# A change to a kernel

A Trainium2 kernel in raw Bass. Each change is traced through the code before it is run; then its result is given, and at the end why.

## The inputs

From the reference program:

~~~python
kernel_name = 'mk_gnn_preln_d2_gnn_r32_a006a5'
~~~

The reference program's inputs, by name, type and shape:

~~~text
x: float32 [3125, 64]
src: int32 [103125]
dst: int32 [103125]
edge_attr_32: float32 [103125, 32]
L0_gnn_W_att: float32 [4, 64, 64]
L0_gnn_a_src: float32 [4, 64]
L0_gnn_a_dst: float32 [4, 64]
L0_gnn_W_g: float32 [64, 64]
L0_gnn_b_g: float32 [64]
L0_gnn_W_w: float32 [128, 64]
L0_gnn_b_w: float32 [64]
L1_gnn_W1: float32 [5, 64, 128]
L1_gnn_b1: float32 [5, 128]
L1_gnn_W2: float32 [5, 128, 64]
L1_gnn_b2: float32 [5, 64]
L1_gnn_We1: float32 [5, 32, 64]
L1_gnn_be1: float32 [5, 64]
L1_gnn_We2: float32 [5, 64, 64]
L1_gnn_be2: float32 [5, 64]
L1_gnn_res_w: float32 [5]
L1_gnn_dot_scale: float32 [5]
L1_gnn_ln_g: float32 [5, 64]
L1_gnn_ln_b: float32 [5, 64]
~~~

## The kernel

This version passes the check below. Parts that the changes do not touch are left out, as marked.

~~~python
from contextlib import ExitStack
import numpy as np
import concourse.bass as bass
from concourse import mybir
from concourse.alu_op_type import AluOpType as ALU
ACT = mybir.ActivationFunctionType
AX = mybir.AxisListType
F32 = mybir.dt.float32
BF16 = mybir.dt.bfloat16
F16 = mybir.dt.float16
I32 = mybir.dt.int32
P = 128
N, F, E, ED = 3125, 64, 103125, 32
H, L = 4, 5
F2 = 2 * F
K = 8
SL = 4
T = -(-E // (P * K)) * K
EP = P * T
CH = T // K
LOOPS = CH // SL - 1
# ... lines 22 to 34 stand in the diff
W1R = F + H
W2R = 2 * F + 1
WH = F + 1
WG = F + H * WH
# ... lines 39 to 42 left out
LEAK = 0.1
EPS = 1e-5
C_W1 = 0
# ... lines 46 to 59 stand in the diff
    def done(self, ins):
        self.n += 1
        ins.then_inc(self.sem, 1)
        return self.n
    def wait(self, n):
        self.eng.wait_ge(self.sem, self.base + n)
    def then(self, ins):
        self.wait(self.done(ins))
def build(nc, x, src, dst, attr, W_att, a_src, a_dst, W_g, b_g, W_w, b_w, W1, b1, W2, b2, We1, be1, We2, be2,
          res_w, dot_scale, ln_g, ln_b, out):
    ctx = ExitStack()
    with ctx:
        def sb(name, shape, dt=F32):
            return ctx.enter_context(nc.sbuf_tensor(name, shape, dt))
        def sem(name):
            return ctx.enter_context(nc.semaphore(name))
# ... lines 76 to 82 stand in the diff
        tableh = dram("tableh", (N, F))
        rows1 = dram("rows1", (EP + 1, F))
        rows2 = dram("rows2", (EP + 1, WG))
# ... lines 86 to 88 left out
        src_i = sb("src_i", [P, T], I32)
        dst_i = sb("dst_i", [P, T], I32)
        dst_f = sb("dst_f", [P, T])
# ... lines 92 to 98 left out
        es_w = sb("es_w", [P, T, H])
        arena = sb("arena", [P, NJ * WG + 4 * K * WG])
# ... lines 101 to 104 left out
        sm_a = union[:, 0:T * H].rearrange("p (t h) -> p t h", h=H)
        sm_b = union[:, T * H:2 * T * H].rearrange("p (t h) -> p t h", h=H)
# ... lines 107 to 119 stand in the diff
        be_tmp = flat4[:, L * F:L * F + L * F // 2].bitcast(BF16).rearrange("p (l f) -> p l f", l=L)
        be_parts = sb("be_parts", [96, L, F], BF16)
# ... lines 122 to 126 left out
        attr_c = cross_flat[:, 4 * P:8 * P].rearrange("p (b d) -> p b d", b=2)
        gring = sb("gring", [P, SL * K * W2R])
        pack = es_w[:, :, :].rearrange("p t h -> p (t h)")[:, 0:L * CW].rearrange("p (l c) -> p l c", l=L)
        gather1 = gring[:, 0:SL * K * W1R].rearrange("p (s k w) -> p s k w", s=SL, k=K)
        gather2 = gring[:, :].rearrange("p (s k w) -> p s k w", s=SL, k=K)
        gatherg = gring[:, 0:SL * K * F].rearrange("p (s k w) -> p s k w", s=SL, k=K)
        stage = arena[:, NJ * WG:]
        msg2 = stage[:, 0:2 * K * WG].rearrange("p (b k w) -> p b k w", b=2, k=K)
        run2 = stage[:, 2 * K * WG:].rearrange("p (b k w) -> p b k w", b=2, k=K)
        t1 = stage[0:NQ, 0:NJ * W1R].rearrange("q (j w) -> q j w", w=W1R)
        t2 = stage[0:NQ, NJ * W1R:NJ * (W1R + W2R)].rearrange("q (j w) -> q j w", w=W2R)
        t_floats = NJ * (W1R + W2R)
# ... lines 139 to 159 stand in the diff
        run_t = by_lane[:, :].rearrange("p (b f k) -> p b f k", b=2, k=K)
# ... lines 161 to 167 left out
        ident = sb("ident", [P, P])
        below = sb("below", [P, P])
        above = sb("above", [P, P])
# ... lines 171 to 176 stand in the diff
        agg = sb("agg", [NQ, NJ, F])
# ... lines 178 to 192 left out
        pen_m = sb("pen_m", [P, 2, P])
# ... lines 194 to 209 left out
        psum = ctx.enter_context(nc.psum_tensor("psum", [P, 8, 512], F32))
# ... lines 211 to 238 left out
        cur_n_ready, cur_ready, z_sb = sem("cur_n_ready"), sem("cur_ready"), sem("z_sb")
# ... lines 240 to 251 stand in the diff
        src_in = [sem(f"src_in{b}") for b in range(2)]
# ... lines 253 to 258 left out
        def chunk_rows(rows, c, width):
            return rows[0:EP, :].rearrange("(p t) w -> p t w", p=P)[:, bass.ds(c * K, K), 0:width]
        def uses(s, n=SL):
# ... lines 262 to 267 stand in the diff
            return 5 * n + 2
# ... lines 269 to 276 left out
        def _(sp):
            sp.dma_start(xin[:, :, :], x.rearrange("(q j) f -> q j f", j=NJ)).then_inc(x_in, 16)
# ... lines 279 to 283 left out
            for to, of in ((src_i, src), (dst_i, dst)):
                sp.dma_start(to[0:P - 1, :], of[0:(P - 1) * T].rearrange("(p t) -> p t", p=P - 1))\
                    .then_inc(edges_in, 16)
                sp.dma_start(to[P - 1:P, 0:LAST], of[(P - 1) * T:E].rearrange("(p t) -> p t", p=1))\
                    .then_inc(edges_in, 16)
# ... lines 289 to 296 stand in the diff
            sp.wait_ge(consts_set, 2)
# ... lines 298 to 300 left out
            for rows, width in ((rows1, F), (rows2, WG), (rowsg, F)):
                sp.dma_start(rows[EP:EP + 1, :], zeros[0:1, 0:width]).then_inc(ed_zeroed, 16)
            pad = T - LAST
            rows = 13
# ... lines 305 to 307 left out
            sp.dma_start(attr_last[0:LAST, :], attr[(P - 1) * T:E, :]).then_inc(attr_padded, 16)
# ... lines 309 to 317 left out
            sp.dma_start(b2_rows[:, :, :], b2.partition_broadcast(NQ)).then_inc(weights_in, 16)
            sp.dma_start(lnp[:, :, 0:F], ln_g.partition_broadcast(NQ)).then_inc(weights_in, 16)
            sp.dma_start(lnp[:, :, F:2 * F], ln_b.partition_broadcast(NQ)).then_inc(weights_in, 16)
# ... lines 321 to 326 stand in the diff
                if c >= 2:
                    sp.wait_ge(at_ps, c - 1)
                most = attr[0:(P - 1) * T, :].rearrange("(p t) d -> p t d", p=P - 1)[:, c * K:(c + 1) * K, :]
# ... lines 330 to 333 left out
            sp.wait_ge(ed_zeroed, 96)
# ... lines 335 to 346 stand in the diff
                    sp.wait_ge(t2h_ready, 1)
# ... lines 348 to 351 left out
            for c in range(CH):
                sp.wait_ge(gat_steps, (c + 3) * K)
                sp.dma_start(chunk_rows(rows2, c, WG), run2[:, c % 2, :, :]).then_inc(rows2_out[c % 2], 16)
            sp.wait_ge(pack_zero, 1)
# ... lines 356 to 368 stand in the diff
                    sp.dma_start(to, of).then_inc(pack_in, 16)
            def load_edges(l, c):
# ... lines 371 to 386 stand in the diff
                sp.dma_start(chunk_rows(rowsg, c, F), run1[:, n % SL, :, :]).then_inc(rowsg_out[n % SL], 16)
            def store_table(l):
# ... lines 389 to 397 stand in the diff
            store_table(0)
            for l in range(L):
# ... lines 400 to 408 left out
            sp.dma_start(out.rearrange("(q j) f -> q j f", j=NJ), xin[:, :, :]).then_inc(out_done, 16)
            sp.wait_ge(out_done, 16)
        @block.gpsimd
        def _(pool):
            def settle():
                pool.sem_inc(passed[0], 1)
# ... lines 415 to 420 stand in the diff
            pool.memset(above[:, :], 1.0).then_inc(consts_set, 1)
            pool.wait_ge(consts_set, 4)
            pool.affine_select(out=ident[:, :], in_=ident[:, :], compare_op=ALU.not_equal, fill=1.0, base=0,
# ... lines 424 to 446 left out
            def gather_chunk(c, s, table, ring, ready, cols):
                for k in range(cols):
                    pool.indirect_dma_start(ring[:, s, k, :], None, table,
                                            bass.IndirectOffsetOnAxis(ap=src_i[:, c * K + k:c * K + k + 1], axis=0))\
                        .then_inc(ready[s], 16)
# ... lines 452 to 487 left out
            for b in range(2):
                pool.wait_ge(rows2_out[b], 16 * uses(b, 2))
            settle()
            gather_nodes(rows2, agg2, agg_in)
            pool.memset(pack, 0.0).then_inc(pack_zero, 1)
            pool.memset(mask_x[:, :, :, 0:1], 0.0).then_inc(mask_x_zero, 1)
            for l in range(L):
                pool.wait_ge(table_out, (l + 1) * (NG * 16))
                settle()
                for c in range(CH):
                    n = l * CH + c
# ... lines 499 to 505 stand in the diff
                gather_nodes(rowsg, agg, agg_in)
        def es_group(act, copy, g):
# ... lines 508 to 512 left out
            copy(t1[:, grp(g), F:F + H], scores[:, :, 0:H]).then_inc(es_sb, 1)
            copy(ed_sb[:, grp(g), :], scores[:, :, H:2 * H]).then_inc(es_sb, 1)
        @block.scalar
        def _(act):
            copy = nc.scalar.copy
            def settle():
                act.sem_inc(passed[2], 1)
# ... lines 520 to 526 left out
            copy(wattT[:, :, :], psum[0:F, 0, 0:H * F].rearrange("p (h i) -> p h i", h=H)).then_inc(v_Tsb, 1)
            act.wait_ge(v_ps, 1)
            copy(vvec[:, :], psum[0:F, 1, 0:2 * H]).then_inc(v_sb, 1)
# ... lines 530 to 554 stand in the diff
            act.wait_ge(w_arg, 1)
            nc.scalar.activation(es_w[:, :, :], es_w[:, :, :], ACT.Exp).then_inc(w_ready, 1)
            def messages(c, s, n):
# ... lines 558 to 565 left out
                copy(msg2[:, s % 2, :, 0:F], gather2[:, s, :, 0:F]).then_inc(hopcopy, 1)
# ... lines 567 to 572 left out
            for j in range(NJ + 1):
                if j < NJ:
                    act.wait_ge(aT_ps, j + 1)
                    copy(aT[:, j % 2, 0:2, :], psum[:, 5, 0:2 * P].rearrange("p (c q) -> p c q", c=2)[:, :, 0:NQ])
                    copy(aT[0:F, j % 2, 2, :], psum[0:F, 5, 2 * P:2 * P + NQ]).then_inc(aT_sb, 1)
                if j:
                    act.wait_ge(catT_ps, j)
                    nc.scalar.activation(catT[:, :], psum[:, 6, 0:NQ], ACT.Identity, scale=cat_s[:, 0:1],
                                         bias=cat_s[:, 1:2]).then_inc(catT_sb, 1)
                if j >= GJ and j % GJ == 3:
                    act.wait_ge(ln_var, NG + j // GJ)
                    ln_sqrt(j // GJ - 1).then_inc(ln_std, 1)
# ... lines 585 to 596 stand in the diff
                     .rearrange("p (k n) -> p k n", n=P)[:, :, 0:NQ]).then_inc(xT_sb, 1)
            def biased(l, g):
                act.wait_ge(y_ps, l * NG + (g + 1))
                y = psum[:, 2:4, :].rearrange("p b n -> p (b n)")[:, 0:GJ * P]\
# ... lines 601 to 617 stand in the diff
                        act.wait_ge(edge_steps, run_done(n - 2))
                    of = mask[:, c * K + 1:(c + 1) * K].unsqueeze(1).to_broadcast([P, F, K - 1])
                    copy(mask_x[:, n % 2, :, 1:K], of).then_inc(mask_set, 1)
                def by_rows(c):
                    n = l * CH + c
                    s = n % SL
                    act.wait_ge(edge_steps, run_done(n))
                    if n >= SL:
# ... lines 626 to 636 stand in the diff
                if more:
                    act.wait_ge(e_ready, l * CH + CH)
# ... lines 639 to 653 left out
            act.wait_ge(pack_in, N_PACK * 16)
# ... lines 655 to 671 left out
        def _(pe):
            mm = nc.tensor.matmul
            def settle():
                pe.sem_inc(passed[1], 1)
            pe.wait_ge(consts_set, N_CONSTS)
            pe.wait_ge(att_in, 48)
            for h in range(H):
                ins = nc.tensor.transpose(psum[0:F, 0, h * F:(h + 1) * F], watt[:, h, :], ident[0:F, 0:F])
            ins.then_inc(v_T, 1)
            pe.wait_ge(v_Tsb, 1)
            for a in range(2):
                for h in range(H):
                    ins = mm(psum[0:F, 1, a * H + h:a * H + h + 1], wattT[:, h, :], avec[:, a, h:h + 1],
                             start=True, stop=True)
            ins.then_inc(v_ps, 1)
            def transpose_group(x_tile, bank, signal):
                for k in range(GJ):
                    ins = nc.tensor.transpose(psum[0:F, bank + k // 4, (k % 4) * P:(k % 4) * P + NQ],
                                              x_tile[:, k, :], ident[0:NQ, 0:NQ])
                ins.then_inc(signal, 1)
            pe.wait_ge(h0_ready, 1)
            transpose_group(t1[:, grp(0), 0:F], 2, h0_T)
            pe.wait_ge(v_sb, 1)
# ... lines 695 to 702 stand in the diff
                for k in range(GJ):
                    ins = mm(psum[0:NQ, 1, 64 + k * 2 * H:64 + (k + 1) * 2 * H], hT[:, k, :], vvec[:, :],
                             start=True, stop=True)
                ins.then_inc(es_ps, 1)
# ... lines 707 to 710 left out
            for a in range(2):
                ins = mm(psum[:, 0, a * P:(a + 1) * P], ones[:, :], diag[:, a, :], start=True, stop=True)
            ins.then_inc(bc_ready, 1)
            degree = psum[0:NQ, 7, 0:NJ]
            mm(degree, zero16[:, :], zero16[:, 0:NJ], start=True, stop=False)
            def degrees(c, s):
                pe.wait_ge(hot_ready, c + 1)
                settle()
                for k in range(K):
                    ins = mm(degree, hot_q[:, s % 2, :, k], hot_j[:, s % 2, :, k], start=False, stop=False)
                ins.then_inc(hot_used, 1)
            def transpose_attr(c):
                b = c % 2
                pe.wait_ge(nat_in[b], 32 * (c // 2 + 1))
                if c >= 2:
                    pe.wait_ge(at_sb, c - 1)
                settle()
# ... lines 728 to 740 stand in the diff
                if j >= 2:
                    pe.wait_ge(cross_sb, j - 1)
                nc.tensor.transpose(psum[:, 2 + j % 2, 0:NQ], crossq[:, j, :], ident[0:NQ, 0:NQ]).then_inc(cross_T, 1)
            def tails_group(g, tail, ready, used, base):
# ... lines 745 to 747 left out
                for k in range(GJ):
                    ins = mm(psum[0:NQ, 4 + g % 3, k * F:(k + 1) * F], cross[:, g * GJ + k, :], tail,
                             start=True, stop=True)
                ins.then_inc(ready, 1)
# ... lines 752 to 772 left out
            for i in range(NJ + 2):
# ... lines 774 to 785 left out
                if i >= 2:
# ... lines 787 to 793 left out
                    ins = mm(o, catT[:, :], ww_sb[:, :], start=False, stop=True)
# ... lines 795 to 806 left out
            def node_mlp(l, tail):
# ... lines 808 to 812 left out
                for g in range(NG):
                    pe.wait_ge(xT_sb, l * NG + (g + 1))
                    settle()
                    for k in range(GJ):
                        ins = mm(psum[:, 2 + k // 4, (k % 4) * P:(k % 4) * P + NQ], cur_n[0:F, C_W1:C_W1 + F2], hT[:, k, :],
                                 start=True, stop=True)
                    ins.then_inc(y_ps, 1)
# ... lines 820 to 826 left out
                    settle()
                    for k in range(GJ):
# ... lines 829 to 845 stand in the diff
                    pe.wait_ge(hot_done, n // 2 + 1)
# ... lines 847 to 861 stand in the diff
                    mm(psum[:, 2 + b, :], ones16[:, :], cur_be[:, :].unsqueeze(1).to_broadcast([96, K, F]),
                       start=True, stop=False, skip_group_check=True)
# ... lines 864 to 882 stand in the diff
            def tail_g(l):
# ... lines 884 to 893 left out
        def _(dve):
            tt = nc.vector.tensor_tensor
            ts = nc.vector.tensor_scalar
            stt = nc.vector.scalar_tensor_tensor
# ... lines 898 to 903 left out
            def square_sum(st, n, g):
                st.wait(n)
                st.then(tt(sq[:, :, :], cen[:, g % 2, :, :], cen[:, g % 2, :, :], ALU.mult))
                nc.vector.tensor_reduce(st_var[:, g % 2, :], sq[:, :, :], AX.X, ALU.add).then_inc(ln_var, 1)
# ... lines 908 to 924 left out
            dve.wait_ge(x_in, 16)
# ... lines 926 to 933 stand in the diff
            st.done(nc.vector.memset(mask[:, 0:1], 0.0))
            st.done(nc.vector.memset(pen[:, T:T + 1], -BIG))
# ... lines 936 to 945 left out
            st.then(tt(r16[:, :], dst_f[:, :], d25[:, :], ALU.subtract))
            dve.wait_ge(consts_set, N_CONSTS)
# ... lines 948 to 955 stand in the diff
            def running_sums(to, c, rows, steps, n, between):
                prev = run1[:, (to - 1) % SL, K - 1, :]
                for k in range(K):
                    stt(run1[:, to, k, :], prev, mask[:, bass.ds(c * K + k, 1)], rows[:, k, :], ALU.mult, ALU.add)\
                        .then_inc(steps, 1)
# ... lines 961 to 966 stand in the diff
                    dve.wait_ge(rows1_out[s], 16 * (c // SL))
                def between(k):
                    if k == 0:
                        dve.wait_ge(hot_used, c + 1)
                        tt(hot_q[:, s % 2, :, :], q16[:, c * K:(c + 1) * K].unsqueeze(1).to_broadcast([P, NQ, K]),
                           qcol[:, :, :], ALU.is_equal)
# ... lines 973 to 978 stand in the diff
            be = Steps(dve, be_steps)
            be.then(nc.vector.tensor_copy(be_tmp[:, :, :], be_rows[:, :, :]))
# ... lines 981 to 986 left out
            for i in range(LOOPS):
                for s in range(SL):
                    hop_chunk(i * SL + s, s, i + 1)
            for c in range(FULL, CH):
                hop_chunk(c, c % SL, c // SL + 1)
            dve.wait_ge(deg_ready, 1)
            st.then(nc.vector.tensor_copy(deg, psum[0:NQ, 7, 0:NJ]))
            nc.vector.tensor_tensor_scan(incl, ones[0:NQ, 0:NJ], deg, 0.0, ALU.mult, ALU.add).then_inc(rowtot, 1)
            dve.wait_ge(rowoff_ps, 1)
            st.then(nc.vector.tensor_copy(rowoff[:, :], psum[0:NQ, 4, 0:1]))
# ... lines 997 to 1000 left out
            ts(last_i[:, :], lastc, float(EP), None, ALU.add).then_inc(last_ready, 1)
# ... lines 1002 to 1011 left out
# ... lines 1012 to 1018 stand in the diff
                                                     ALU.add, ALU.max))
# ... lines 1020 to 1106 left out
            def residual(g):
                dve.wait_ge(x1_ps, g + 1)
                tt(x1[:, grp(g), :], xin[:, grp(g), :], psum[0:NQ, 7, 0:GJ * F].rearrange("q (k f) -> q k f", f=F),
                   ALU.add).then_inc(x1_used, 1)
# ... lines 1111 to 1118 left out
            def one_hot(pair, j0, j1):
                b = pair % 2
# ... lines 1121 to 1127 stand in the diff
                dve.wait_ge(h_sb, l * NG + NG)
                st.then(nc.vector.tensor_copy(parts[:, :, 0, :], hsb[:, :, :]))
# ... lines 1130 to 1132 left out
            def leaky(l, g):
                dve.wait_ge(z_sb, l * NG + (g + 1))
                stt(yp[:, :, :], z[:, :, :], LEAK, z[:, :, :], ALU.mult, ALU.max).then_inc(y_sb, 1)
            def add_b2(l, g):
                dve.wait_ge(h_ps, l * NG + (g + 1))
                tt(hsb[:, grp(g), :], psum[0:NQ, 7, 0:GJ * F].rearrange("q (k f) -> q k f", f=F),
                   b2_rows[:, bass.ds(l, 1), :].to_broadcast([NQ, GJ, F]), ALU.add).then_inc(h_sb, 1)
            def edge_sums(l, gs):
# ... lines 1141 to 1143 left out
                def edge_chunk(c):
                    n = l * CH + c
                    s, b = n % SL, n % 2
                    def piece(i):
                        at = (1 - b) * PIECES + i
# ... lines 1149 to 1161 stand in the diff
                    dve.wait_ge(edge_steps, msg_done(n))
                    first = msgg[:, b, :, 0]
                    if c:
                        stt(first, run_t[:, 1 - b, :, K - 1], mask[:, c * K:c * K + 1], first, ALU.mult, ALU.add)\
                            .then_inc(edge_steps, 1)
                    else:
                        dve.sem_inc(edge_steps, 1)
                    piece(2)
                    dve.wait_ge(edge_steps, carry_done(n))
# ... lines 1171 to 1173 left out
                    for f in (0, F // 2):
                        half = slice(f, f + F // 2)
                        nc.vector.tensor_tensor_scan(run_t[:, b, half, :].rearrange("p f k -> p (f k)"),
                                                     mask_x[:, b, half, :].rearrange("p f k -> p (f k)"),
                                                     msgg[:, b, half, :].rearrange("p f k -> p (f k)"), 0.0, ALU.mult, ALU.add)\
                            .then_inc(edge_steps, 1)
# ... lines 1180 to 1245 left out
            node_norm(L - 1, gs, False)
            dve.wait_ge(x_ready, (L + 1) * NG)
# ... lines 1248 to 1254 stand in the diff
def kernel(x, src, dst, edge_attr_32, **weights):
# ... lines 1256 to 1263 left out
    for i, a in enumerate(ordered):
        a = np.ascontiguousarray(a)
        arrays[f"in_{i}_dram"] = a
        args.append(nc.dram_tensor(f"in_{i}_dram", a.shape, mybir.dt.from_np(a.dtype), kind="ExternalInput").ap())
# ... lines 1268 to 1270 left out
~~~

## The check

Each version is built for the chip and then run in the instruction-level simulator with its race detector on. The run must end, and the outputs must be finite and agree with the reference within bounds. A version can fail by a data race, a semaphore race, a deadlock, NaN or inf, wrong values, a read of memory that it has not written, or a refusal by the build. The simulator fills memory that was never written with NaN and refuses most reads of bytes that still belong to an earlier tile.

## Change 1, to the kernel above

~~~diff
--- before.py
+++ after.py
@@ -22,13 +22,16 @@
 FULL = LOOPS * SL
 LAST = E - (P - 1) * T
 ON_ACT = 4
-KPE = 2
-PE_COLS = CH * KPE
-KP = K - KPE
+KPE = (2, 3)
+KMAX = max(KPE)
+WIDE = sum(KPE) * P
+PE_COLS = CH * KMAX
 PIECES = 4
 NJ = 25
-HOT = 2 * NJ * 2 * KPE * P // 2
+NJA = 20
+HOT = 2 * NJA * WIDE // 2
 PAIRS = (5 * CH + 1) // 2
+ACT_RING = 5
 NQ = N // NJ
 GJ = 5
 NG = NJ // GJ
@@ -46,14 +49,10 @@
 C_W2 = C_W1 + F2
 C_B1 = C_W2 + F
 CN = C_B1 + 1
-C_E1 = 0
-C_E2 = C_E1 + 2 * P
-C_BE1 = C_E2 + P
-CE = C_BE1 + 1
+CE = P
 CW = CN + CE
-C_E2N = CE
-C_BE1N = C_E2N + P
-CP = C_BE1N + 1
+C_BE1 = 2 * P
+CE1 = C_BE1 + 1
 class Steps:
     def __init__(self, eng, sem, base=0):
         self.eng, self.sem, self.base, self.n = eng, sem, base, 0
@@ -76,7 +75,7 @@
         def dram(name, shape, dt=F32):
             return nc.dram_tensor(name, shape, dt, kind="Internal").ap()
         attr_last = dram("attr_last", (T, ED))
-        attr_t = dram("attr_t", (CH, P, 2 * P))
+        acts = dram("acts", (L, CH, P, 4 * P))
         pe_src = dram("pe_src", (PE_COLS, P), F16)
         table1 = dram("table1", (N, W1R))
         table2 = dram("table2", (N, W2R))
@@ -107,13 +106,13 @@
         d25 = union[:, 2 * T * H:2 * T * H + T]
         reached = union[:, 2 * T * H:2 * T * H + H * P].rearrange("p (h n) -> p h n", h=H)
         zeros = union[:, 0:T * H // 2]
-        hot = arena[0:NQ, 0:HOT].bitcast(BF16).rearrange("q (b j d n) -> q b j d n", b=2, j=NJ, d=2)
+        hot_a = arena[0:NQ, 0:HOT].bitcast(BF16).rearrange("q (b j n) -> q b j n", b=2, j=NJA)
         node_id = sb("node_id", [NQ, NJ])
-        src_row = dst_f[0:NQ, 0:2 * KPE * P].bitcast(F16).rearrange("q (b d n) -> q b d n", b=2, d=2)
+        src_row = dst_f[0:NQ, 0:WIDE].bitcast(F16).rearrange("q (b n) -> q b n", b=2)
         q16 = union[:, T * H:T * H + T // 2].bitcast(F16)
         r16 = union[:, T * H + T // 2:T * H + T].bitcast(F16)
         src_cols = sb("src_cols", [P, PE_COLS])
-        src_T = sb("src_T", [P, 2, P], F16)
+        src_T = sb("src_T", [P, 3, P], F16)
         diag4 = sb("diag4", [P, H, P])
         flat4 = diag4[0:96, :, :].rearrange("p h n -> p (h n)")
         be_rows = flat4[:, 0:L * F].rearrange("p (l f) -> p l f", l=L)
@@ -139,21 +138,24 @@
         after = 2 * K * WG
         highest = stage[:, after:after + T * H].rearrange("p (t h) -> p t h", h=H)
         from_right = gring[:, 0:T * H].rearrange("p (t h) -> p t h", h=H)
+        act_out_ring = stage[:, after:after + ACT_RING * 4 * P].rearrange("p (r n) -> p r n", r=ACT_RING)
+        be_leak = sb("be_leak", [P, L])
+        e1_at = after + T * H
+        e1 = stage[:, e1_at:e1_at + L * CE1].rearrange("p (l c) -> p l c", l=L)
+        assert ACT_RING * 4 * P <= T * H and e1_at + L * CE1 <= 4 * K * WG - WG
         used = [HOT - NJ * WG]
         def part(width):
             used[0] += width
             return stage[:, used[0] - width:used[0]]
         beyond = SL * K * F
-        attr_T = gring[:, beyond:beyond + SL * 2 * P].rearrange("p (s d) -> p s d", s=SL)
-        msgg = gring[:, beyond + SL * 2 * P:beyond + SL * 2 * P + 2 * K * F].rearrange("p (b f k) -> p b f k", b=2, k=K)
-        act_p = part(8 * P).rearrange("p (b n) -> p b n", b=2)
-        act_n = part(8 * P).rearrange("p (b n) -> p b n", b=2)
+        msgg = gring[:, beyond:beyond + 2 * K * F].rearrange("p (b f k) -> p b f k", b=2, k=K)
+        act_in = part(SL * 4 * P).rearrange("p (s n) -> p s n", s=SL)
         cat2 = gring[0:NQ, 0:2 * GJ * (H + 1) * F].rearrange("q (b k w) -> q b k w", b=2, k=GJ)
         aT = gring[:, 2 * GJ * (H + 1) * F:2 * GJ * (H + 1) * F + 6 * NQ].rearrange("p (b c q) -> p b c q", b=2, c=3)
         yp = part(GJ * NQ).rearrange("p (k n) -> p k n", k=GJ)
         z = part(GJ * NQ).rearrange("p (k n) -> p k n", k=GJ)
         cur_n = part(CN)
-        cur = part(CP)
+        cur = part(CE)
         hsb = part(NJ * F)[0:NQ, :].rearrange("q (j f) -> q j f", j=NJ)
         run1 = sb("run1", [P, SL, K, F])
         by_lane = sb("by_lane", [P, 2 * K * F])
@@ -171,6 +173,9 @@
         zero16 = sb("zero16", [P, NQ], BF16)
         ones = sb("ones", [P, P])
         xin = sb("xin", [NQ, NJ, F])
+        hot_b = (xin[:, :, :].rearrange("q j f -> q (j f)"),
+                 es_w[0:NQ, :, :].rearrange("p t h -> p (t h)")[:, L * CW:])
+        hot_b = [v[:, 0:(NJ - NJA) * WIDE // 2].bitcast(BF16).rearrange("q (j n) -> q j n", n=WIDE) for v in hot_b]
         x_nodes = sb("x_nodes", [NQ, 2 * NJ * F])
         x1 = x_nodes[:, 0:NJ * F].rearrange("q (j f) -> q j f", f=F)
         xg = x_nodes[:, NJ * F:].rearrange("q (j f) -> q j f", f=F)
@@ -240,12 +245,14 @@
         xT_ps, xT_sb, y_ps, y_sb, h_ps, h_sb, table_out = (sem(n) for n in (
             "xT_ps", "xT_sb", "y_ps", "y_sb", "h_ps", "h_sb", "table_out"))
         gg_ready = [sem(f"gg_ready{s}") for s in range(SL)]
-        attr_in = [sem(f"attr_in{s}") for s in range(SL)]
-        at_ps, at_sb, ye_ps, ye_sb, e_ready, edge_steps = (sem(n) for n in (
-            "at_ps", "at_sb", "ye_ps", "ye_sb", "e_ready", "edge_steps"))
+        act_ready = [sem(f"act_ready{s}") for s in range(SL)]
+        at_ps, at_sb, ya_ps, ya_sb, e_ready, edge_steps = (sem(n) for n in (
+            "at_ps", "at_sb", "ya_ps", "ya_sb", "e_ready", "edge_steps"))
+        e1_zero, e1_in, bc_used = sem("e1_zero"), sem("e1_in"), sem("bc_used")
+        be_leak_set, ya_z = sem("be_leak_set"), sem("ya_z")
         rowsg_out = [sem(f"rowsg_out{s}") for s in range(SL)]
         nat_in = [sem(f"nat_in{b}") for b in range(2)]
-        attr_out = [sem(f"attr_out{b}") for b in range(2)]
+        act_out = [sem(f"act_out{l}") for l in range(L)]
         mask_set, mask_x_zero, rows_ready = sem("mask_set"), sem("mask_x_zero"), sem("rows_ready")
         src_cols_set, src_T_ps, src_T_sb, pe_src_out = (sem(n) for n in (
             "src_cols_set", "src_T_ps", "src_T_sb", "pe_src_out"))
@@ -262,6 +269,12 @@
             return len(range(s, CH, n))
         def node_rows(table):
             return table.rearrange("(q j) w -> q j w", j=NJ)
+        def hot_at(pair, j):
+            b = pair % 2
+            return hot_a[:, b, j, :] if j < NJA else hot_b[b][:, j - NJA, :]
+        def found(n):
+            b = n % 2
+            return psum[:, 4 + b:6 + b, :].rearrange("p b n -> p (b n)").rearrange("p (m n) -> p m n", n=2 * P)[:, 0:KPE[b], 0:3 * F]
         def sum_done(n):
             return 5 * n + 1
         def msg_done(n):
@@ -289,8 +302,9 @@
             for g in range(NG):
                 if g == NG - 1:
                     sp.wait_ge(src_T_sb, 1)
-                    sp.dma_start(pe_src[0:P, :], src_T[:, 0, :]).then_inc(pe_src_out, 16)
-                    sp.dma_start(pe_src[P:, :], src_T[0:PE_COLS - P, 1, :]).then_inc(pe_src_out, 16)
+                    for i in range(3):
+                        rows = min(P, PE_COLS - i * P)
+                        sp.dma_start(pe_src[i * P:i * P + rows, :], src_T[0:rows, i, :]).then_inc(pe_src_out, 16)
                 sp.wait_ge(es_sb, 2 * g + 2)
                 sp.dma_start(node_rows(table1)[:, grp(g), :], t1[:, grp(g), :]).then_inc(t1_out, 16)
             sp.dma_start(node_rows(ed_nodes), ed_sb[:, :, :]).then_inc(ed_out, 16)
@@ -321,6 +335,17 @@
             with nc.allow_non_contiguous_dma(reason="one number per layer"):
                 sp.dma_start(lnp[:, :, 2 * F], dot_scale.partition_broadcast(NQ)).then_inc(weights_in, 16)
                 sp.dma_start(lnp[:, :, 2 * F + 1], res_w.partition_broadcast(NQ)).then_inc(weights_in, 16)
+            sp.wait_ge(e1_zero, 1)
+            with nc.allow_non_contiguous_dma(reason="bias vectors"):
+                for q in range(4):
+                    col = (q // 2) * P + (q % 2) * F
+                    sp.dma_start(e1[q * ED:(q + 1) * ED, :, col:col + F], We1.rearrange("l a d -> a l d")).then_inc(e1_in, 16)
+                for q in range(2):
+                    sp.dma_start(e1[q * F:(q + 1) * F, :, C_BE1], be1.rearrange("l d -> d l")).then_inc(e1_in, 16)
+            def store_acts(c):
+                for l in range(L):
+                    sp.wait_ge(ya_sb, c * L + l + 1)
+                    sp.dma_start(acts[l, c, :, :], act_out_ring[:, l, :]).then_inc(act_out[l], 16)
             def load_nat(c):
                 b = c % 2
                 to = attr_nat[:, b, :].rearrange("p (k d) -> p k d", d=ED)
@@ -335,12 +360,13 @@
             load_nat(0)
             load_nat(1)
             for c in range(CH):
-                sp.wait_ge(at_sb, c + 1)
-                sp.dma_start(attr_t[c, :, :], attr_c[:, c % 2, :]).then_inc(attr_out[c % 2], 16)
                 if c + 2 < CH:
                     load_nat(c + 2)
+                if c:
+                    store_acts(c - 1)
                 sp.wait_ge(hop_steps, (c + 1) * K)
                 sp.dma_start(chunk_rows(rows1, c, F), run1[:, c % SL, :, :]).then_inc(rows1_out[c % SL], 16)
+            store_acts(CH - 1)
             for g in range(NG):
                 sp.wait_ge(t2_ready, g + 1)
                 if g == 0:
@@ -356,13 +382,8 @@
             loads = [(pack[0:F, :, C_W1:C_W1 + F2], W1.rearrange("l d m -> d l m")),
                      (pack[:, :, C_W2:C_W2 + F], W2.rearrange("l m d -> m l d")),
                      (pack[:, :, C_B1], b1.rearrange("l m -> m l"))]
-            for q in range(4):
-                col = C_E1 + (q // 2) * P + (q % 2) * F
-                loads.append((pack[q * ED:(q + 1) * ED, :, CN + col:CN + col + F], We1.rearrange("l a d -> a l d")))
             for q in range(2):
-                col = C_E2 + q * F
-                loads.append((pack[q * F:(q + 1) * F, :, CN + col:CN + col + F], We2.rearrange("l d e -> d l e")))
-                loads.append((pack[q * F:(q + 1) * F, :, CN + C_BE1], be1.rearrange("l d -> d l")))
+                loads.append((pack[q * F:(q + 1) * F, :, CN + q * F:CN + (q + 1) * F], We2.rearrange("l d e -> d l e")))
             assert len(loads) == N_PACK
             with nc.allow_non_contiguous_dma(reason="bias vectors"):
                 for to, of in loads:
@@ -371,16 +392,16 @@
                 n = l * CH + c
                 s = n % SL
                 if n >= SL:
-                    sp.wait_ge(ye_ps, n - SL + 1)
-                sp.dma_start(attr_T[:, s, :], attr_t[c, :, :]).then_inc(attr_in[s], 16)
+                    sp.wait_ge(e_ready, n - SL + 1)
+                sp.dma_start(act_in[:, s, :], acts[l, c, :, :]).then_inc(act_ready[s], 16)
                 if n % 2 == 0:
                     if n >= SL:
                         sp.wait_ge(hot_done, n // 2 - 1)
                     for d in range(2):
-                        at = (n + d) % CH * KPE
-                        of = pe_src[at:at + KPE, :].rearrange("m e -> (m e)")
-                        sp.dma_start(src_row[:, n // 2 % 2, d, :], of.partition_broadcast(NQ))\
-                            .then_inc(src_in[n // 2 % 2], 16)
+                        at = (n + d) % CH * KMAX
+                        of = pe_src[at + KMAX - KPE[d]:at + KMAX, :].rearrange("m e -> (m e)")
+                        sp.dma_start(src_row[:, n // 2 % 2, d * KPE[0] * P:(d * KPE[0] + KPE[d]) * P],
+                                     of.partition_broadcast(NQ)).then_inc(src_in[n // 2 % 2], 16)
             def store_g(l, c):
                 n = l * CH + c
                 sp.wait_ge(rows_ready, n + 1)
@@ -389,9 +410,9 @@
                 for g in range(NG):
                     sp.wait_ge(h_sb, l * NG + (g + 1))
                     sp.dma_start(node_rows(tableh)[:, grp(g), :], hsb[:, grp(g), :]).then_inc(table_out, 16)
-            for b in range(2):
-                sp.wait_ge(attr_out[b], 16 * uses(b, 2))
-            sp.wait_ge(pe_src_out, 32)
+            for l in range(L):
+                sp.wait_ge(act_out[l], 16 * CH)
+            sp.wait_ge(pe_src_out, 48)
             sp.wait_ge(x_ready, NG)
             for c in range(SL):
                 load_edges(0, c)
@@ -415,6 +436,7 @@
             pool.memset(eps_f[:, :], F * F * EPS).then_inc(eps_set, 1)
             pool.memset(src_i[:, :], 0).then_inc(pads_set, 1)
             pool.memset(dst_i[:, :], 4095).then_inc(pads_set, 1)
+            pool.memset(e1[:, :, :], 0.0).then_inc(e1_zero, 1)
             pool.memset(ident[:, :], 0.0).then_inc(consts_set, 1)
             pool.memset(zeros[:, :], 0.0).then_inc(consts_set, 1)
             pool.memset(below[:, :], 1.0).then_inc(consts_set, 1)
@@ -499,7 +521,7 @@
                     if n >= SL:
                         pool.wait_ge(edge_steps, msg_done(n - SL))
                         settle()
-                    gather_chunk(c, n % SL, tableh, gatherg, gg_ready, KP)
+                    gather_chunk(c, n % SL, tableh, gatherg, gg_ready, K - KPE[n % 2])
                 for s in range(SL):
                     pool.wait_ge(rowsg_out[s], 16 * len(range(s, (l + 1) * CH, SL)))
                 settle()
@@ -530,25 +552,38 @@
             for g in range(NG):
                 if g == NG - 1:
                     act.wait_ge(src_T_ps, 1)
-                    copy(src_T[:, 0, :], psum[:, 6, 0:P])
-                    copy(src_T[0:PE_COLS - P, 1, :], psum[0:PE_COLS - P, 6, P:2 * P]).then_inc(src_T_sb, 1)
+                    copy(src_T[:, 0:2, :], psum[:, 6, 0:2 * P].rearrange("p (i e) -> p i e", i=2))
+                    copy(src_T[0:PE_COLS - 2 * P, 2, :], psum[0:PE_COLS - 2 * P, 6, 2 * P:3 * P]).then_inc(src_T_sb, 1)
                 es_group(act, copy, g)
             copy(t2[:, :, F:2 * F], t1[:, :, 0:F]).then_inc(t2h_ready, 1)
             act.wait_ge(weights_in, N_WEIGHTS * 16)
             act.wait_ge(consts_set, N_CONSTS)
             nc.scalar.activation(cat_s[0:F, 0:1], ident[0:F, 0:1], ACT.Copy, scale=0.0, bias=1.0 / H).then_inc(packed, 1)
             nc.scalar.activation(cat_s[F:P, 0:1], ident[F:P, 0:1], ACT.Copy, scale=0.0, bias=1.0).then_inc(packed, 1)
+            def leaked(c):
+                for l in range(L):
+                    i = c * L + l
+                    act.wait_ge(ya_ps, i + 1)
+                    if c:
+                        act.wait_ge(act_out[l], 16 * c)
+                        settle()
+                    nc.scalar.activation(act_out_ring[:, l, :], psum[:, i % 4, :], ACT.Identity, bias=be_leak[:, l:l + 1],
+                                         scale=LEAK).then_inc(ya_z, 1)
+            act.wait_ge(e1_in, 96)
+            nc.scalar.mul(be_leak[:, :], e1[:, :, C_BE1], LEAK).then_inc(be_leak_set, 1)
+            act.wait_ge(be_leak_set, 1)
             for c in range(CH):
                 b = c % 2
                 act.wait_ge(at_ps, c + 1)
                 if c >= 2:
-                    act.wait_ge(attr_out[b], 16 * (c // 2))
+                    act.wait_ge(ya_ps, (c - 1) * L)
                     settle()
                 copy(attr_c[:, b, :], psum[:, 4 + b, 0:2 * P]).then_inc(at_sb, 1)
+                if c:
+                    leaked(c - 1)
                 act.wait_ge(g1_ready[c % SL], 16 * K * (c // SL + 1))
                 copy(es_w[:, c * K:(c + 1) * K, :], gather1[:, c % SL, :, F:F + H]).then_inc(es_done, 1)
-            for b in range(2):
-                act.wait_ge(attr_out[b], 16 * uses(b, 2))
+            leaked(CH - 1)
             for j in range(NJ):
                 act.wait_ge(cross_T, j + 1)
                 copy(cross[:, j, :], psum[:, 2 + j % 2, 0:NQ]).then_inc(cross_sb, 1)
@@ -585,12 +620,8 @@
             def node_weights(l):
                 copy(cur_n[:, :], pack[:, bass.ds(l, 1), 0:CN].rearrange("p a c -> p (a c)")).then_inc(cur_n_ready, 1)
             def edge_weights(l):
-                copy(cur[:, 0:CE], pack[:, bass.ds(l, 1), CN:].rearrange("p a c -> p (a c)")).then_inc(cur_ready, 1)
+                copy(cur[:, :], pack[:, bass.ds(l, 1), CN:].rearrange("p a c -> p (a c)")).then_inc(cur_ready, 1)
                 copy(cur_be[:, :], be_parts[:, bass.ds(l, 1), :].rearrange("p a f -> p (a f)")).then_inc(cur_ready, 1)
-                act.wait_ge(cur_ready, l * 4 + 2)
-                nc.scalar.mul(cur[:, C_E2N:C_E2N + P], cur[:, C_E2:C_E2 + P], -LEAK).then_inc(cur_ready, 1)
-                nc.scalar.mul(cur[:, C_BE1N:C_BE1N + 1], cur[:, C_BE1:C_BE1 + 1], -1.0).then_inc(cur_ready, 1)
-                act.wait_ge(cur_ready, l * 4 + 4)
             def copy_xT(l, g):
                 act.wait_ge(xT_ps, l * NG + (g + 1))
                 copy(hT[:, :, :], psum[0:F, 0:2, :].rearrange("p b n -> p (b n)")[:, 0:GJ * P]
@@ -601,17 +632,6 @@
                     .rearrange("p (k n) -> p k n", n=P)[:, :, 0:NQ]
                 nc.scalar.activation(z[:, :, :], y, ACT.Identity, bias=cur_n[:, C_B1:C_B1 + 1]).then_inc(z_sb, 1)
             def edge_acts(l):
-                def relu_edges(c):
-                    n = l * CH + c
-                    b = n % 2
-                    act.wait_ge(ye_ps, n + 1)
-                    if n >= 2:
-                        act.wait_ge(e_ready, n - 1)
-                        settle()
-                    nc.scalar.activation(act_p[:, b, :], psum[:, b, :], ACT.Relu, bias=cur[:, C_BE1:C_BE1 + 1])\
-                        .then_inc(ye_sb, 1)
-                    nc.scalar.activation(act_n[:, b, :], psum[:, b, :], ACT.Relu, bias=cur[:, C_BE1N:C_BE1N + 1],
-                                         scale=-1.0).then_inc(ye_sb, 1)
                 def spread_mask(c):
                     n = l * CH + c
                     if n >= 2:
@@ -626,11 +646,9 @@
                         act.wait_ge(rowsg_out[s], 16 * (n // SL))
                         settle()
                     copy(run1[:, s, :, :], run_t[:, n % 2, :, :].rearrange("p f k -> p k f")).then_inc(rows_ready, 1)
-                relu_edges(0)
                 spread_mask(0)
                 for c in range(CH):
                     if c + 1 < CH:
-                        relu_edges(c + 1)
                         spread_mask(c + 1)
                     by_rows(c)
             def node_acts(l, more):
@@ -695,8 +713,10 @@
             for g in range(NG):
                 if g == NG - 1:
                     pe.wait_ge(src_cols_set, 1)
-                    nc.tensor.transpose(psum[:, 6, 0:P], src_cols[:, 0:P], ident[:, :])
-                    nc.tensor.transpose(psum[0:PE_COLS - P, 6, P:2 * P], src_cols[:, P:], ident[:, :]).then_inc(src_T_ps, 1)
+                    for i in range(3):
+                        rows = min(P, PE_COLS - i * P)
+                        ins = nc.tensor.transpose(psum[0:rows, 6, i * P:(i + 1) * P], src_cols[:, i * P:i * P + rows], ident[:, :])
+                    ins.then_inc(src_T_ps, 1)
                 pe.wait_ge(h0_Tsb, g + 1)
                 if g:
                     pe.wait_ge(es_sb, 2 * g)
@@ -728,13 +748,32 @@
                 for u in range(2):
                     ins = nc.tensor.transpose(psum[:, 4 + b, u * P:(u + 1) * P], attr_nat[:, b, u * P:(u + 1) * P], ident[:, :])
                 ins.then_inc(at_ps, 1)
+            def first_halves(c):
+                b = c % 2
+                pe.wait_ge(at_sb, c + 1)
+                settle()
+                for l in range(L):
+                    i = c * L + l
+                    if i >= 4:
+                        pe.wait_ge(ya_sb, i - 3)
+                        settle()
+                    for u in range(2):
+                        ins = mm(psum[:, i % 4, u * 2 * P:(u + 1) * 2 * P], e1[:, l, u * P:(u + 1) * P], attr_c[:, b, :],
+                                 start=True, stop=True)
+                    ins.then_inc(ya_ps, 1)
             pe.sem_inc(hot_used, 2)
+            pe.wait_ge(bc_used, 2)
+            pe.wait_ge(e1_in, 96)
             for c in range(CH):
                 transpose_attr(c)
+                if c:
+                    first_halves(c - 1)
                 degrees(c, c % SL)
+            first_halves(CH - 1)
             mm(degree, zero16[:, :], zero16[:, 0:NJ], start=False, stop=True).then_inc(deg_ready, 1)
             pe.wait_ge(rowtot, 1)
             pe.wait_ge(at_sb, CH)
+            pe.wait_ge(ya_sb, CH * L)
             mm(psum[0:NQ, 4, 0:1], above[0:NQ, 0:NQ], incl[:, NJ - 1:NJ], start=True, stop=True).then_inc(rowoff_ps, 1)
             pe.wait_ge(crossq_ready, 1)
             for j in range(NJ):
@@ -829,17 +868,6 @@
                         ins = mm(psum[0:NQ, 7, k * F:(k + 1) * F], yp[:, k, :], cur_n[:, C_W2:C_W2 + F], start=True, stop=True)
                     ins.then_inc(h_ps, 1)
             def edge_products(l):
-                def first_half(c):
-                    n = l * CH + c
-                    s, b = n % SL, n % 2
-                    pe.wait_ge(attr_in[s], 16 * (n // SL + 1))
-                    if n >= 2:
-                        pe.wait_ge(ye_sb, 2 * (n - 1))
-                    settle()
-                    for u in range(2):
-                        ins = mm(psum[:, b, u * 2 * P:(u + 1) * 2 * P], cur[:, C_E1 + u * P:C_E1 + (u + 1) * P],
-                                 attr_T[:, s, :], start=True, stop=True)
-                    ins.then_inc(ye_ps, 1)
                 def look_up(c):
                     n = l * CH + c
                     b = n % 2
@@ -847,15 +875,16 @@
                     if n >= 2:
                         pe.wait_ge(edge_steps, sum_done(n - 2))
                     settle()
-                    for m in range(KPE):
+                    for m in range(KPE[b]):
+                        at = (b * KPE[0] + m) * P
                         for j in range(NJ):
-                            ins = mm(psum[:, 4 + 3 * b, m * 3 * F:(m + 1) * 3 * F], hot[:, n // 2 % 2, j, b, m * P:(m + 1) * P],
+                            ins = mm(found(n)[:, m, :], hot_at(n // 2, j)[:, at:at + P],
                                      parts[:, j, :, :].rearrange("q a f -> q (a f)"), start=(j == 0), stop=(j == NJ - 1))
                     ins.then_inc(found_ps, 1)
                 def second_half(c):
                     n = l * CH + c
                     b = n % 2
-                    pe.wait_ge(ye_sb, (n + 1) * 2)
+                    pe.wait_ge(act_ready[n % SL], 16 * (n // SL + 1))
                     if n >= 2:
                         pe.wait_ge(edge_steps, msg_done(n - 2))
                     settle()
@@ -864,19 +893,14 @@
                     for u in range(4):
                         o = psum[:, 2 + b, u * P:(u + 1) * P]
                         at = ((u % 2) * 2 + u // 2) * P
-                        mm(o, act_p[:, b, at:at + P], cur[:, C_E2:C_E2 + P], start=False, stop=False, skip_group_check=True)
-                        ins = mm(o, act_n[:, b, at:at + P], cur[:, C_E2N:C_E2N + P], start=False,
-                                 stop=(u == 3), skip_group_check=True)
+                        ins = mm(o, act_in[:, n % SL, at:at + P], cur[:, :], start=False, stop=(u == 3), skip_group_check=True)
                     ins.then_inc(e_ready, 1)
-                pe.wait_ge(cur_ready, l * 4 + 4)
-                first_half(0)
+                pe.wait_ge(cur_ready, l * 2 + 2)
                 pe.wait_ge(parts_ready, l + 1)
                 settle()
                 for c in range(CH):
-                    if c + 1 < CH:
-                        first_half(c + 1)
+                    second_half(c)
                     look_up(c)
-                    second_half(c)
                 pe.wait_ge(rows_ready, (l + 1) * CH)
                 pe.wait_ge(edge_steps, run_done(l * CH + CH - 1))
                 settle()
@@ -926,8 +950,8 @@
             for g in range(NG + 1):
                 norm_relu(st, xin, g, t1, g, h0_ready)
             dve.wait_ge(edges_in, 64)
-            st.done(nc.vector.tensor_copy(src_cols[:, :].rearrange("p (c m) -> p c m", m=KPE),
-                                          src_i[:, :].rearrange("p (c k) -> p c k", k=K)[:, :, K - KPE:]))
+            st.done(nc.vector.tensor_copy(src_cols[:, :].rearrange("p (c m) -> p c m", m=KMAX),
+                                          src_i[:, :].rearrange("p (c k) -> p c k", k=K)[:, :, K - KMAX:]))
             dve.wait_ge(dve_steps, st.n)
             ts(src_cols[:, :], src_cols[:, :], float(MID), None, ALU.subtract).then_inc(src_cols_set, 1)
             st.then(nc.vector.tensor_copy(dst_f[:, :], dst_i[:, :]))
@@ -948,8 +972,9 @@
             ts(diag[:, 0, :], ident[:, :], dst_f[:, T - 1:T], None, ALU.mult)
             ts(diag[:, 1, :], ident[:, :], dst_f[:, 0:1], None, ALU.mult).then_inc(diag_ready, 1)
             dve.wait_ge(bc_ready, 1)
-            st.done(ts(pen_m[:, 0, :], psum[:, 0, 0:P], dst_f[:, 0:1], None, ALU.is_equal))
-            st.then(ts(pen_m[:, 1, :], psum[:, 0, P:2 * P], dst_f[:, T - 1:T], None, ALU.is_equal))
+            ts(pen_m[:, 0, :], psum[:, 0, 0:P], dst_f[:, 0:1], None, ALU.is_equal).then_inc(bc_used, 1)
+            ts(pen_m[:, 1, :], psum[:, 0, P:2 * P], dst_f[:, T - 1:T], None, ALU.is_equal).then_inc(bc_used, 1)
+            dve.wait_ge(bc_used, 2)
             st.done(tt(pen_m[:, 0, :], pen_m[:, 0, :], below[:, :], ALU.mult))
             st.then(tt(pen_m[:, 1, :], pen_m[:, 1, :], above[:, :], ALU.mult))
             st.then(ts(pen_m[:, :, :], pen_m[:, :, :], 1.0, BIG, ALU.subtract, ALU.mult))
@@ -961,6 +986,11 @@
                     prev = run1[:, to, k, :]
                     between(k)
                     dve.wait_ge(steps, n + (k + 1))
+            def leaky_edges(c, l):
+                i = c * L + l
+                dve.wait_ge(ya_z, i + 1)
+                stt(act_out_ring[:, l, :], psum[:, i % 4, :], e1[:, l, C_BE1:C_BE1 + 1], act_out_ring[:, l, :],
+                    ALU.add, ALU.max).then_inc(ya_sb, 1)
             def hop_chunk(c, s, n):
                 dve.wait_ge(g1_ready[s], n * (16 * K))
                 if c >= SL:
@@ -973,6 +1003,8 @@
                     if k == 1:
                         tt(hot_j[:, s % 2, :, :], r16[:, c * K:(c + 1) * K].unsqueeze(1).to_broadcast([P, NJ, K]),
                            jcol[:, :, :], ALU.is_equal).then_inc(hot_ready, 1)
+                    if c and 2 <= k < 2 + L:
+                        leaky_edges(c - 1, k - 2)
                 running_sums(s, c, gather1[:, s, :, 0:F], hop_steps, c * K, between)
             dve.wait_ge(ed_zeroed, 96)
             dve.wait_ge(weights_in, N_WEIGHTS * 16)
@@ -1012,7 +1044,11 @@
             st.done(tt(crossq, bounds, first.unsqueeze(2).to_broadcast([NQ, NJ, P]), ALU.is_gt))
             st.then(tt(crossq2, bounds, last.unsqueeze(2).to_broadcast([NQ, NJ, P]), ALU.is_le))
             tt(crossq, crossq, crossq2, ALU.mult).then_inc(crossq_ready, 1)
+            for l in range(L):
+                leaky_edges(CH - 1, l)
             dve.wait_ge(es_done, CH)
+            for l in range(L):
+                dve.wait_ge(act_out[l], 16 * CH)
             for h in range(H):
                 st.done(nc.vector.tensor_tensor_scan(highest[:, :, h], pen[:, 0:T], es_w[:, :, h], 0.0, ALU.add, ALU.max))
                 st.done(nc.vector.tensor_tensor_scan(from_right[:, ::-1, h], pen[:, T:0:-1], es_w[:, ::-1, h], 0.0,
@@ -1121,7 +1157,7 @@
                 if j0 == 0:
                     dve.wait_ge(src_in[b], 32 * (pair // 2 + 1))
                 for j in range(j0, j1):
-                    ins = ts(hot[:, b, j, :, :], src_row[:, b, :, :], node_id[:, j:j + 1], None, ALU.is_equal)
+                    ins = ts(hot_at(pair, j), src_row[:, b, :], node_id[:, j:j + 1], None, ALU.is_equal)
                 if j1 == NJ:
                     ins.then_inc(hot_done, 1)
             def split_h(st, l):
@@ -1149,13 +1185,12 @@
                         if (n + 3) // 2 < PAIRS:
                             one_hot((n + 3) // 2, NJ * at // (2 * PIECES), NJ * (at + 1) // (2 * PIECES))
                     dve.wait_ge(found_ps, n + 1)
-                    nc.vector.tensor_reduce(gatherg[:, s, KP:, :], psum[:, 4 + 3 * b, 0:KPE * 3 * F]
-                                            .rearrange("p (m a f) -> p m f a", m=KPE, a=3), AX.X, ALU.add)\
-                        .then_inc(edge_steps, 1)
+                    nc.vector.tensor_reduce(gatherg[:, s, K - KPE[b]:, :], found(n).rearrange("p m (a f) -> p m f a", a=3),
+                                            AX.X, ALU.add).then_inc(edge_steps, 1)
                     piece(0)
                     dve.wait_ge(edge_steps, sum_done(n))
                     dve.wait_ge(e_ready, n + 1)
-                    dve.wait_ge(gg_ready[s], 16 * KP * (n // SL + 1))
+                    dve.wait_ge(gg_ready[s], 16 * (K - KPE[b]) * (n // SL + 1))
                     tt(msgg[:, b, :, :].rearrange("p f k -> p k f"), psum[:, 2 + b, :].rearrange("p (k f) -> p k f", f=F),
                        gatherg[:, s, :, :], ALU.mult).then_inc(edge_steps, 1)
                     piece(1)
@@ -1248,7 +1283,7 @@
             tt(xin[:, :, :], x1[:, :, :], xg[:, :, :], ALU.add).then_inc(out_ready, 1)
     return nc
 N_WEIGHTS = 4 + 1 + 4 + 4
-N_PACK = 3 + 4 + 4
+N_PACK = 3 + 2
 N_CONSTS = 19
 N_BE = 6
 N_GINE_STEPS = 2 + NG * (4 + 3) + 3
~~~

### Trace

1. The diff, hunk by hunk.
 - Constants: `KPE = (2, 3)`, KMAX 3, WIDE 640, PE_COLS 303, NJA 20, HOT, ACT_RING 5; pack columns (CE = 128), `CE1` = 257.
 - DRAM: `acts` replaces `attr_t`.
 - SBUF views: `hot_a`, `hot_b`, `src_row`, `src_T`, `act_out_ring`, `e1`, `be_leak`, `act_in`, `msgg`, `cur`.
 - Semaphores: `act_ready`, `ya_ps`, `ya_z`, `ya_sb`, `e1_zero`, `e1_in`, `bc_used`, `be_leak_set`, `act_out`.
 - Helpers `hot_at` and `found` (banks 4 to 6).
 - SP: three `pe_src` stores, six `e1` loads, `store_acts`, smaller pack loads, new `load_edges`.
 - Pool: memset of `e1`, gather count `K - KPE[n % 2]`.
 - ACT: `leaked(c)`; `relu_edges` removed; two-step `edge_weights`.
 - PE: three source transposes, `first_halves` in banks 0 to 3 during the hop phase, `look_up` and `second_half` rewritten.
 - DVE: `bc_used`, `leaky_edges` inside `hop_chunk` and after `crossq_ready`, `act_out` waits, `one_hot` and the reduce.
 - `N_PACK` = 5.

2. Sizes. T = 808, CH = 101, WG = 324. HOT = 2·20·640/2 = 12800, as before (2·25·2·2·128/2). `stage` holds 10368 floats, and `used` starts at 4700. After `act_in` (2048) it is 6748, `yp` 7373, `z` 7998, `cur_n` (193) 8191, `cur` 8319, `hsb` 9919. This fits. `act_out_ring` is stage 5184 to 7744 and `e1` is 8416 to 9701, below the assert's 10044. `hot_b[0]` needs 1600 floats and `xin` has exactly 1600. `hot_b[1]` starts at 5·321 = 1605 in `es_w`, leaving 1627. All fit. The SBUF growth is about 700 bytes; the total cannot be formed.

3. Source rows. `src_cols` is [128, 303]. The transposes give 128, 128 and 47 rows; ACT copies slots 0 and 1 whole and 47 rows of slot 2. SP stores the same counts and later waits `pe_src_out` 48 = 3·16. For d = 0 the row slice is at+1 to at+3 (k = 6, 7), matching `gatherg[:, s, K - KPE[b]:]` from 6. For d = 1 it is k = 5, 6, 7, placed at column 256 and ending at 640. `look_up` reads (b·2 + m)·128, which is the same place. Closed.

4. `found(n)`: does b = 0 overlap b = 1 in bank 5? A slot is 256 columns, so slots 0 and 1 of b = 0 lie in bank 4. For b = 1, slots 0 and 1 lie in bank 5 and slot 2 in bank 6. There is no shared bank. Each m runs its whole j chain before the next `start=True`, so the Trainium skill's page "PSUM — Partial Sum Buffer", which says a first matmul clears the bank's bits but not its data, causes no loss.

5. `e1`: the pool memset increments `e1_zero`; SP waits for 1 and then issues 4 + 2 DMAs, 96 in all. ACT and PE both wait for `e1_in` 96. DVE reads `e1` only after `ya_z`, which follows ACT's wait. The arithmetic is max(y + b, 0.1y + 0.1b), which is the leaky ReLU; `be_leak` is guarded by `be_leak_set`. Closed.

6. Banks 0 to 3 before `first_halves(0)`. Bank 0 was read by `pen_m`, and PE waits `bc_used` 2. Bank 1 was read by ACT's `es_group`; `pe.wait_ge(at_sb, c + 1)` follows an ACT copy queued after those reads, and the skill calls the ScalarE queue strict FIFO. `e1_in` also comes after SP's `es_sb` waits. Closed.

7. Steady state at c = 50. PE runs `transpose_attr(50)`, then `first_halves(49)` with i = 245 to 249, waiting `ya_sb` 242 to 246. DVE chunk 49 ran `leaky_edges(48, ·)`, leaving `ya_sb` at 245. So i = 245 to 248 proceed (242 to 245). ACT writes ring slot 0 after `act_out[0]` reaches 16·49, which SP stored for chunk 48. DVE chunk 50 at k = 2 runs `leaky_edges(49, 0)`, giving 246, and releases i = 249. DVE's `hot_used` 51 needs degrees up to chunk 48, queued on PE before `first_halves(48)`. No cycle.
 First trips: i = 0 to 3 have no wait. i = 4 waits for 1, supplied by DVE chunk 1 at k = 2. Its `hot_used` 2 comes from the initial `sem_inc`. Fine.
 `attr_c[b]` reuse at c = 2: ACT waits `ya_ps` 5, so `first_halves(0)` has finished. Fine.

8. The last trip. The hop loop ends at c = 100, which runs `leaky_edges(99, ·)`, i = 495 to 499. `ya_sb` is then 500. Who completes i = 500 to 504? DVE's `for l in range(L): leaky_edges(CH - 1, l)`, placed after `crossq_ready`. Straight after the hop chunks DVE has `dve.wait_ge(deg_ready, 1)`, with no line between.
 PE's order is `first_halves(CH - 1)` and then `mm(degree, ..., stop=True).then_inc(deg_ready, 1)`. Inside `first_halves(100)`, i = 500, 501, 502, 503 wait for 497 to 500 and pass. For i = 504 the line `pe.wait_ge(ya_sb, i - 3)` asks for 501.
 Can anything raise `ya_sb` to 501? The semaphore is new, so its increments are in the diff: only `leaky_edges`. The 501st is `leaky_edges(100, 0)`, behind DVE's `deg_ready` wait. PE therefore waits for DVE and DVE for PE.

9. Is the count off by one? Bank i%4 for i = 504 is bank 0, last used by i = 500, whose DVE read is the 501st increment. The wait really needs the unfinished tail. A second cycle lies behind it: PE has `pe.wait_ge(ya_sb, CH * L)` = 505 before the `rowoff_ps` matmul, while DVE has `dve.wait_ge(rowoff_ps, 1)` before its last `leaky_edges`. Either stops the kernel on every schedule.

10. Do the other engines stop too? ACT in `leaked(100)` passes l = 0 to 3 once their `act_out[l]` counts reach 1600, since SP stores chunk 99 in its c = 100 trip. It then waits `ya_ps` 505. SP's `store_acts(100)` waits `ya_sb` 501. Neither can free PE or DVE.

11. Remaining places. `act_in[s]` is reloaded after `e_ready` n - 3, whose matmuls read it. `cur_ready` counts two per layer, matching `l * 2 + 2`. `hot_b` is first written after `src_in`, which SP raises only after `x_ready` NG, so the `residual` reads of `xin` are past. `highest` overlaps `act_out_ring`, and DVE waits all `act_out` counts first. No earlier fault appears.

12. Weighing: the hop phase runs cleanly to its last chunk, then PE at i = 504 and DVE at `deg_ready` wait on each other with certainty, before any output exists. The forecast is a deadlock.

Verdict before the run: it deadlocks (chance of passing: 2 in 100).

### Result

The version deadlocked.

~~~text
DeadlockException: Deadlock detected!
simulate(): machine quiescent with 17 timeline(s) still parked — deadlock:
  core 0 I-1611: parked on SemWait { wait: SyncWait { sync_type: semaphore, id: 209, ant_name: Some("ya_sb"), wait_mode: sem_ge_imm, wait_value: Some(501), wait_reg: None }, receive_overhead_ns: 0 }
  core 0 I-22791: parked on SemWait { wait: SyncWait { sync_type: semaphore, id: 208, ant_name: Some("ya_ps"), wait_mode: sem_ge_imm, wait_value: Some(505), wait_reg: None }, receive_overhead_ns: 4 }
  core 0 I-32024: parked on SemWait { wait: SyncWait { sync_type: semaphore, id: 209, ant_name: Some("ya_sb"), wait_mode: sem_ge_imm, wait_value: Some(501), wait_reg: None }, receive_overhead_ns: 12 }
  core 0 I-73505: parked on SemWait { wait: SyncWait { sync_type: semaphore, id: 140, ant_name: Some("deg_ready"), wait_mode: sem_ge_imm, wait_value: Some(1), wait_reg: None }, receive_overhead_ns: 7 }
[cut]
~~~

## Trying a fix

Steps 8 to 10 already found it. `I-1611` and `I-32024` want `ya_sb` 501, `I-22791` wants `ya_ps` 505, and `I-73505` wants `deg_ready` 1. The message is cut. The last `leaky_edges` calls must precede the `deg_ready` wait, which also clears step 9's `rowoff_ps` cycle.

~~~diff
--- before.py
+++ after.py
@@ -1022,4 +1022,6 @@
             for c in range(FULL, CH):
                 hop_chunk(c, c % SL, c // SL + 1)
+            for l in range(L):
+                leaky_edges(CH - 1, l)
             dve.wait_ge(deg_ready, 1)
             st.then(nc.vector.tensor_copy(deg, psum[0:NQ, 7, 0:NJ]))
@@ -1045,6 +1047,4 @@
             st.then(tt(crossq2, bounds, last.unsqueeze(2).to_broadcast([NQ, NJ, P]), ALU.is_le))
             tt(crossq, crossq, crossq2, ALU.mult).then_inc(crossq_ready, 1)
-            for l in range(L):
-                leaky_edges(CH - 1, l)
             dve.wait_ge(es_done, CH)
             for l in range(L):
~~~

After the move, `leaky_edges(100, 0)` needs only `ya_z` 501, which ACT gives once `act_out[0]` is 1600. It raises `ya_sb` to 501, PE runs i = 504, and the count reaches 505 before `rowoff_ps`. No count or buffer changes, and `e1` and the ring are read earlier than before. The risk is a second fault in the later layer loop, where `act_in`, `hot_b` and `found` have not yet run and some lines are left out. Chance of passing: 82 in 100.

The patched version passed the check.

The run confirms that both cycles are gone; the patched version was not run on a chip. The patch cures the fault and keeps the whole change. It orders more than the cure needs: the `deg` copy and the `incl` scan now queue behind all five calls. By the printed waits, only `leaky_edges(CH - 1, 0)` has to precede the `deg_ready` wait, and the other four could stand just before `dve.wait_ge(rowoff_ps, 1)`; that placement was not run.

## Why change 1 failed

The deciding rule comes from the code: on in-order queues, each wait needs an increment queued behind the other. Before the change, the DVE input of PE's hop loop ahead of `deg_ready` was `hot_ready`, which came from the hop chunks, ahead of DVE's wait. A chip would hang too (not run). The Trainium skill's "Debugging Trainium Hangs" names unsatisfiable semaphore waits as a usual cause of hangs.

The trace in hindsight. The forecast was right, and by the real cause. Steps 8 to 10 decided it and hold: the message printed the values that step 10 had predicted for ACT and SP. The second cycle, of step 9, is absent from the patched version, since all five late calls now come before DVE's `rowoff_ps` wait. The pass of the patched version settles for the simulator the doubts closed in steps 2 to 7 and 11. Step 6 (earlier reads of banks 1 to 3) and step 11 (the `xin` reads) rested partly on left-out lines.

To carry over. When a change delays a consumer by one chunk and drains it after the loop, count its increments at the producer's last trip, and check that each increment which the producer still needs before it raises a later signal is queued ahead of the consumer's wait on that signal. Other parts of the drain may come after that wait.
